# A change to a kernel

A Trainium2 kernel in raw Bass. Each change is traced through the code before it is run; then its result is given, and at the end why.

## The inputs

From the reference program:

~~~python
kernel_name = 'mk_decoder_postln_d1_seqx_r4_5eb078'
~~~

The reference program's inputs, by name, type and shape:

~~~text
x: float32 [4, 1024, 256]
ctx_1024: float32 [4, 154, 256]
L0_attn_omega: float32 [1, 1, 512]
L0_attn_Win: float32 [1024, 256]
L0_attn_Wl: float32 [512, 512]
L0_attn_bl: float32 [512]
L0_attn_Wv: float32 [512, 512]
L0_attn_bv: float32 [512]
L0_attn_Wout: float32 [256, 512]
L0_ffn_w_freq_real: float32 [256, 256]
L0_ffn_w_freq_imag: float32 [256, 256]
L0_ffn_bias: float32 [256]
~~~

## The kernel

This version passes the check below. Parts that the changes do not touch are left out, as marked.

~~~python
import math
from contextlib import ExitStack
import concourse.bass as bass
from concourse import mybir
ALU = mybir.AluOpType
ACT = mybir.ActivationFunctionType
AX = mybir.AxisListType
F32 = mybir.dt.float32
BF16 = mybir.dt.bfloat16
I32 = mybir.dt.int32
P = 128
B, T, D = 4, 1024, 256
DI = 512
KD = D // P
CT = DI // P
L = 32
NCH = 4
GT = L * NCH
NG = T // GT
CB = CT * B
SEG = NCH * CB
# ... lines 22 to 27 left out
def recurrence_block(nc, dram, HG, cst):
    with ExitStack() as ctx:
        def sb(name, shape, dt=F32):
            return ctx.enter_context(nc.sbuf_tensor(name, shape, dt))
        def sem(name):
            return ctx.enter_context(nc.semaphore(name))
        bank = [ctx.enter_context(nc.psum_tensor(f"bank{i}", [P, 512], F32)) for i in range(8)]
        PJ = bank[0:4]
        GR, TI, CQ, CP = bank[4:8]
        win_t = sb("win_t", [P, KD, 2 * DI])
        wc = sb("wc", [P, 2, KD, DI])
        bias = cst["bias"]
        tri = cst["tri"]
        xT = sb("xT", [P, 2, KD, B, GT])
        lam = [sb(f"lam{i}", [P, SEG, L1]) for i in range(2)]
        S = sb("S", [P, SEG, L1])
# ... lines 44 to 47 left out
        keep = sb("keep", [P, CB, L1])
        sz = sb("sz", [P, 2, NTOK])
        E = sb("E", [P, CB, L1])
        H = [sb(f"H{i}", [P, CB, L1]) for i in range(2)]
        gm = sb("gm", [P, NCH, 2, L])
        vc = sb("vc", [P, NCH, 2])
        negc = [sb(f"negc{i}", [P, NCH]) for i in range(2)]
        w = [sb(f"w{i}", [P, NCH]) for i in range(2)]
        N = sb("N", [P, NCH, L])
        Tm = sb("Tm", [P, NCH, L])
        St = sb("St", [P, NCH, L])
# ... lines 59 to 64 stand in the diff
        HGf = HG[:, :, :, :].rearrange("p c b t -> p (c b t)")
        wlv = HGf[:, 0:2 * CT * DI].rearrange("p (w i j) -> p w i j", w=2, i=CT)
        win_x = HGf[:, 2 * CT * DI:2 * CT * DI + CT * D].rearrange("p (i d) -> p i d", i=CT)
        ld = {k: sem("ld_" + k) for k in ("w", "small", "x0", "x1")}
        s_const, s_wc, s_wce, s_slope = sem("s_const"), sem("s_wc"), sem("s_wce"), sem("s_slope")
        pe = {k: sem("pe_" + k) for k in "lzvx"}
        ev = {k: sem("ev_" + k) for k in "lvxz"}
        act_sz = sem("act_sz")
        s_fix = sem("s_fix")
        s_scan, s_gex, s_lam, s_ginv = sem("s_scan"), sem("s_gex"), sem("s_lam"), sem("s_ginv")
        s_u, s_kb, s_nb, s_a, s_rng = sem("s_u"), sem("s_kb"), sem("s_nb"), sem("s_a"), sem("s_rng")
        pe_gram, s_t, pe_y, act_y, pe_t = sem("pe_gram"), sem("s_t"), sem("pe_y"), sem("act_y"), sem("pe_t")
        pe_q, s_qs, pe_p, s_e, s_h, s_g = sem("pe_q"), sem("s_qs"), sem("pe_p"), sem("s_e"), sem("s_h"), sem("s_g")
        xfree = sem("xfree")
        s_flag = sem("s_flag")
# ... lines 80 to 83 left out
        def _(sp_):
            sp_.dma_start(wlv, dram["wlv_t"].rearrange("w (i p) j -> p w i j", p=P)).then_inc(ld["w"], 16)
            sp_.dma_start(win_x, dram["win"][0:DI, :].rearrange("(i p) d -> p i d", p=P)).then_inc(ld["w"], 16)
            sp_.dma_start(win_t[:, :, :], dram["win_t"].rearrange("(k p) n -> p k n", p=P)).then_inc(ld["w"], 16)
            sp_.dma_start(bias[:, :, :], dram["bias"]).then_inc(ld["small"], 16)
            for k in ("tri", "eye", "quad", "last"):
                sp_.dma_start(cst[k][:], dram[k]).then_inc(ld["small"], 16)
            def load_x(g, par):
                for k in range(KD):
                    sp_.dma_start(xT[:, par, k], dram["x_t"][k][:, :, bass.ds(g * GT, GT)]).then_inc(ld[f"x{par}"], 16)
            load_x(0, 0)
            load_x(1, 1)
            with sp_.Fori(1, NG // 2) as pair:
                for par in range(2):
                    sp_.wait_ge(pe["x"], (pair * 2 + (par - 1)) * CT)
                    load_x(pair * 2 + par, par)
        def group_loop(eng, body):
            body(-1, 1, False, True, True)
            with eng.Fori(0, NG // 2 - 1) as pair:
                body(pair * 2, 0, True, True, True)
                body(pair * 2 + 1, 1, True, True, True)
            body(NG - 2, 0, True, True, False)
            body(NG - 1, 1, True, False, False)
        @block.tensor
        def _(te):
            te.wait_ge(ld["w"], 48)
            for j in range(2):
                for m in range(KD):
                    for i in range(CT):
# ... lines 113 to 132 stand in the diff
                for n in range(NCH):
                    for c in range(CT):
                        for b in range(B):
                            s = (n * CT + c) * B + b
# ... lines 137 to 147 stand in the diff
                        last = te.matmul(TI[q, L * n:L * n + L], N[q, n, :], St[q, n, :], start=True, stop=True)
# ... lines 149 to 155 stand in the diff
                        last = te.matmul(TI[q, P + L * n:P + L * n + L], Ym[q, n, :], Tm[q, n, :], start=True, stop=True)
                last.then_inc(pe_t, 1)
            def chain_q(g, par, n):
                te.wait_ge(s_h, NCH * g + n + 1)
                h0 = H[(n + 1) % 2]
                for c in range(CT):
                    for b in range(B):
                        last = te.matmul(CQ[L * b:L * b + L, 0:1], U[par][:, (n * CT + c) * B + b, :],
                                         h0[:, c * B + b, L:L1], start=(c == 0), stop=(c == CT - 1))
                last.then_inc(pe_q, 1)
            def chain_p(g, par, n):
                te.wait_ge(s_qs, NCH * g + n + 1)
# ... lines 168 to 173 stand in the diff
                project("l", 0, 0, c)
            def body(g, par, chain, do_vx, do_zl):
                nxt = 1 - par
                if chain:
                    chain_q(g, par, 0)
                if do_vx:
                    project("v", g + 1, nxt, 0)
                if chain:
                    chain_p(g, par, 0)
                if do_vx:
                    for c in range(1, CT):
                        project("v", g + 1, nxt, c)
                if chain:
                    chain_q(g, par, 1)
                if do_vx:
                    project("x", g + 1, nxt, 0)
                if chain:
                    chain_p(g, par, 1)
                if do_vx:
                    for c in range(1, CT):
                        project("x", g + 1, nxt, c)
                if chain:
                    chain_q(g, par, 2)
                if do_zl:
                    project("z", g + 2, par, 0)
                if chain:
                    chain_p(g, par, 2)
                if do_zl:
                    project("z", g + 2, par, 1)
                if do_vx:
                    gram(g + 1, nxt)
                if do_zl:
                    project("z", g + 2, par, 2)
# ... lines 207 to 215 stand in the diff
                    project("l", g + 2, par, 0)
                if chain:
                    chain_p(g, par, 3)
                for lv in range(1, len(LEVELS)):
# ... lines 220 to 228 stand in the diff
        @block.scalar
        def _(act):
            act.wait_ge(s_slope, 2)
            act.activation(sp[:, 1], sp[:, 0], ACT.Exp, scale=-1.0).then_inc(s_slope, 1)
            act.wait_ge(s_slope, 4)
            act.activation(sp[:, 3], sp[:, 2], ACT.Ln).then_inc(s_slope, 1)
            for i in range(4):
# ... lines 236 to 242 stand in the diff
                act.wait_ge(pe["z"], CT * G + c + 1)
                if not (isinstance(G, int) and G == 0 and c < 2):
                    act.wait_ge(ev["z"], CT * G + c - 1)
                act.activation(sz[:, c % 2, :], PJ[c][:, :], ACT.Sigmoid).then_inc(act_sz, 1)
            def evac_l(G, par, c):
                act.wait_ge(pe["l"], CT * G + c + 1)
                act.activation(seg(lam[par], 0, c)[:, :, :, 1:L1], bank_view(c), ACT.Sigmoid,
                               bias=bias[:, 0, c:c + 1]).then_inc(ev["l"], 1)
            def evac_y(G, lv):
                act.wait_ge(pe_y, len(LEVELS) * G + lv + 1)
                act.activation(Ym[:, :, :].rearrange("p n l -> p (n l)"), TI[:, 0:P], ACT.Copy).then_inc(act_y, 1)
# ... lines 254 to 257 left out
            def body(g, par, chain, do_vx, do_zl):
                nxt = 1 - par
                G = g + 1
                if do_vx:
                    if chain:
                        act.wait_ge(s_h, NCH * g + 1)
                    for c in range(CT):
                        act.wait_ge(pe["v"], CT * G + c + 1)
                        act.activation(seg(V[nxt], 0, c), bank_view(c), ACT.Identity,
                                       bias=bias[:, 1, c:c + 1]).then_inc(ev["v"], 1)
                    act.wait_ge(s_scan, NCH * (G + 1))
                    for c in range(CT):
                        act.activation(seg(U[nxt], 0, c), seg(S, 0, c)[:, :, :, 0:L], ACT.Exp,
                                       scale=slope[:, 0, c:c + 1]).then_inc(s_gex, 1)
                    for c in range(CT):
                        lc = seg(lam[nxt], 0, c)[:, :, :, 1:L1]
                        act.activation(lc, lc, ACT.Exp, scale=slope[:, 0, c:c + 1]).then_inc(s_lam, 1)
                    act.wait_ge(s_gex, CT * (G + 1))
                    for c in range(CT):
                        sc = seg(S, 0, c)
                        act.activation(sc, sc, ACT.Exp, scale=slope[:, 1, c:c + 1]).then_inc(s_ginv, 1)
                    for c in range(CT):
                        act.wait_ge(pe["x"], CT * G + c + 1)
                        act.activation(seg(X[nxt], 0, c), bank_view(c), ACT.Copy).then_inc(ev["x"], 1)
                if do_zl:
# ... lines 283 to 285 left out
                if do_vx:
                    evac_y(G, 0)
                if do_zl:
# ... lines 289 to 291 left out
                    evac_l(g + 2, par, 0)
                for lv in range(1, len(LEVELS)):
                    if do_vx:
                        evac_y(G, lv)
                    if do_zl:
                        evac_l(g + 2, par, lv)
# ... lines 298 to 309 stand in the diff
            dve.wait_ge(s_slope, 1)
            dve.tensor_tensor(sp[:, 0], om, sp[:, 4], ALU.max).then_inc(s_slope, 1)
            dve.wait_ge(s_slope, 3)
            dve.tensor_scalar(sp[:, 2], sp[:, 1], 1.0, None, ALU.add).then_inc(s_slope, 1)
            dve.wait_ge(s_slope, 5)
            steps = [
                lambda: dve.tensor_scalar(sp[:, 4], sp[:, 2], 1.0, None, ALU.subtract),
                lambda: dve.tensor_scalar(sp[:, 5], sp[:, 4], 0.0, None, ALU.is_equal),
                lambda: dve.tensor_tensor(sp[:, 4], sp[:, 4], sp[:, 5], ALU.add),
                lambda: dve.reciprocal(sp[:, 6], sp[:, 4]),
                lambda: dve.tensor_tensor(sp[:, 3], sp[:, 3], sp[:, 6], ALU.mult),
                lambda: dve.tensor_tensor(sp[:, 3], sp[:, 3], sp[:, 5], ALU.add),
                lambda: dve.tensor_tensor(sp[:, 3], sp[:, 3], sp[:, 1], ALU.mult),
                lambda: dve.scalar_tensor_tensor(sp[:, 7], om, 0.0, sp[:, 3], ALU.max, ALU.add),
                lambda: dve.tensor_scalar(slope[:, 0], sp[:, 7], -8.0, None, ALU.mult),
                lambda: dve.tensor_scalar(slope[:, 1], sp[:, 7], 8.0, None, ALU.mult),
# ... lines 326 to 329 left out
            def mul_z(G, c):
                dve.wait_ge(act_sz, CT * G + c + 1)
                out = HG[:, c, :, bass.ds(G * GT, GT)]
                dve.tensor_tensor(out, PJ[c][:, :].rearrange("p (b t) -> p b t", b=B),
# ... lines 334 to 336 left out
            def prefix(G, par):
                dve.wait_ge(ev["l"], CT * (G + 1))
                if isinstance(G, int) and G == 0:
                    dve.memset(lam[par][:, 0:CB, 1:2], 0.0).then_inc(s_fix, 1)
# ... lines 341 to 343 left out
                for n in range(NCH):
                    dve.tensor_tensor_scan(flat(S, n), keep[:, :, :].rearrange("p s l -> p (s l)"), flat(lam[par], n),
                                           0.0, ALU.mult, ALU.add).then_inc(s_scan, 1)
            def make_u(G, par):
                dve.wait_ge(ev["v"], CT * (G + 1))
                if isinstance(G, int) and G == 0:
                    dve.memset(V[par][:, 0:CB, 0:1], 0.0).then_inc(s_fix, 1)
                    dve.wait_ge(s_fix, 2)
                dve.wait_ge(s_gex, CT * (G + 1))
                dve.tensor_tensor(U[par][:, :, :], U[par][:, :, :], V[par][:, :, :], ALU.mult).then_inc(s_u, 1)
            def make_k(G, par):
                dve.wait_ge(s_ginv, CT * (G + 1))
                if not (isinstance(G, int) and G == 0):
# ... lines 357 to 362 stand in the diff
            def make_b(G, par):
                dve.wait_ge(ev["x"], CT * (G + 1))
                if isinstance(G, int) and G == 0:
                    dve.tensor_copy(H[1][:, :, L], X[0][:, 0:CB, 0]).then_inc(s_h, 1)
                    dve.wait_ge(s_h, 1)
                dve.scalar_tensor_tensor(X[par][:, :, :], lam[par][:, :, 1:L1], 1.0, X[par][:, :, :],
                                         ALU.subtract, ALU.mult).then_inc(s_nb, 1)
                dve.wait_ge(s_nb, G + 1)
                dve.tensor_tensor(KB[:, :, 1, :], X[par][:, :, :], S[:, :, 1:L1], ALU.mult).then_inc(s_kb, 1)
            def mask(k):
                return tri[:, k, :].unsqueeze(1).broadcast_to([P, NCH, L])
            def t_start(G, par):
# ... lines 375 to 380 left out
                dve.tensor_reduce(vc[:, :, :], gm[:, :, :, :], AX.X, ALU.add).then_inc(s_t, 1)
# ... lines 382 to 397 left out
                dve.tensor_tensor(Tm[:, :, :], Tm[:, :, :], mask(0), ALU.add).then_inc(s_t, 1)
                dve.wait_ge(s_t, base + 9)
                dve.transpose(St[:, :, :], Tm[:, :, :]).then_inc(s_t, 1)
                dve.wait_ge(s_t, base + 10)
            def level(G, par, lv):
                base = TOPS * G + TSTART + 3 * lv
                dve.wait_ge(pe_t, len(LEVELS) * G + lv + 1)
                R = TI[:, P:2 * P].rearrange("p (n l) -> p n l", n=NCH)
                dve.tensor_tensor(gm[:, :, 0, :], R, mask(3 + lv), ALU.mult).then_inc(s_t, 1)
                dve.wait_ge(s_t, base + 1)
                dve.tensor_tensor(Tm[:, :, :], Tm[:, :, :], gm[:, :, 0, :], ALU.add).then_inc(s_t, 1)
                dve.wait_ge(s_t, base + 2)
                if lv < len(LEVELS) - 1:
                    dve.transpose(St[:, :, :], Tm[:, :, :]).then_inc(s_t, 1)
                    dve.wait_ge(s_t, base + 3)
                else:
                    for b in range(B):
                        q = slice(L * b, L * b + L)
                        dve.transpose(Sd[par][q, :, b, :], Tm[q, :, :]).then_inc(s_t, 1)
                    dve.wait_ge(s_t, base + 2 + B)
            def chain(g, par, n):
# ... lines 419 to 421 left out
                dve.tensor_copy(E[:, :, 0:1], h0[:, :, L:L1]).then_inc(s_e, 1)
# ... lines 423 to 427 left out
                dve.tensor_tensor(E[:, :, 1:L1].rearrange("p (c b) l -> p c b l", c=CT),
# ... lines 429 to 431 left out
                dve.tensor_tensor(E[:, :, 1:L1], E[:, :, 1:L1], X[par][:, s0:s0 + CB, :], ALU.subtract).then_inc(s_e, 1)
                dve.wait_ge(s_e, 3 * q + 3)
                dve.tensor_tensor_scan(h1[:, :, :].rearrange("p s l -> p (s l)"), flat(lam[par], n),
                                       E[:, :, :].rearrange("p s l -> p (s l)"), 0.0, ALU.mult, ALU.add).then_inc(s_h, 1)
# ... lines 436 to 440 left out
            for c in range(CT):
                mul_z(0, c)
            def body(g, par, do_chain, do_vx, do_zl):
                nxt = 1 - par
                if do_chain:
# ... lines 446 to 459 stand in the diff
                if do_vx:
                    t_start(g + 1, nxt)
                if do_zl:
                    mul_z(g + 2, 2)
                    mul_z(g + 2, 3)
                if do_vx:
                    level(g + 1, nxt, 0)
                if do_chain:
                    chain(g, par, 3)
                if do_vx:
                    for lv in range(1, len(LEVELS)):
                        level(g + 1, nxt, lv)
# ... lines 472 to 478 left out
def general_recurrence_block(nc, dram, HG, cst):
    with ExitStack() as ctx:
        def sb(name, shape, dt=F32):
            return ctx.enter_context(nc.sbuf_tensor(name, shape, dt))
        def sem(name):
            return ctx.enter_context(nc.semaphore(name))
        bank = [ctx.enter_context(nc.psum_tensor(f"g_bank{i}", [P, 512], F32)) for i in range(8)]
        PJ, PC, SUM = bank[0:4], bank[4:6], bank[6]
        win_t = sb("g_win_t", [P, KD, 2 * DI])
        win_x = sb("g_win_x", [P, CT, D])
        wlv = sb("g_wlv", [P, 2, CT, DI])
        wc = sb("g_wc", [P, 2, KD, DI])
        xg = sb("g_x", [P, KD, B, GT])
        lam = sb("g_lam", [P, CB, GT])
# ... lines 493 to 500 left out
        s = {k: sem("g_" + k) for k in ("w", "x", "wc", "wce", "init", "pj", "sig", "ev", "lam", "evz", "fix", "nb",
# ... lines 502 to 513 left out
        def _(sp):
            def program():
                sp.dma_start(wlv[:], dram["wlv_t"].rearrange("w (i p) j -> p w i j", p=P)).then_inc(s["w"], 16)
                sp.dma_start(win_x[:], dram["win"][0:DI, :].rearrange("(i p) d -> p i d", p=P)).then_inc(s["w"], 16)
                sp.dma_start(win_t[:], dram["win_t"].rearrange("(k p) n -> p k n", p=P)).then_inc(s["w"], 16)
                def body(g, first):
                    if not first:
                        sp.wait_ge(s["pj"], 4 * CT * g)
                    for k in range(KD):
                        src = dram["x_t"][k][:, :, bass.ds(g * GT, GT)]
                        sp.dma_start(xg[:, k], src).then_inc(s["x"], 16)
                groups(sp, body)
            when_flagged(sp, program)
        @block.tensor
        def _(te):
            def program():
                te.wait_ge(s["w"], 48)
                for j in range(2):
                    for m in range(KD):
                        for i in range(CT):
                            last = te.matmul(PJ[2 * j + m][:, :], win_x[:, i, m * P:(m + 1) * P], wlv[:, j, i, :],
                                             start=(i == 0), stop=(i == CT - 1))
                        last.then_inc(s["wc"], 1)
                te.wait_ge(s["wce"], 4)
                te.wait_ge(s["init"], 2)
                def body(g, first):
                    te.wait_ge(s["x"], (g + 1) * (16 * KD))
                    if not first:
                        te.wait_ge(s["done"], g)
                    for n in range(4 * CT):
                        kind, c = n // CT, n % CT
# ... lines 545 to 550 left out
                        for k in range(KD):
                            if kind in (0, 2):
                                lhs = wc[:, kind // 2, k, c * P:(c + 1) * P]
                            else:
                                o = DI * (kind == 1) + c * P
                                lhs = win_t[:, k, o:o + P]
# ... lines 557 to 564 left out
        def _(act):
            def program():
                for i in range(4):
                    act.wait_ge(s["wc"], i + 1)
                    act.activation(wc[:, i // 2, i % 2, :], PJ[i][:, :], ACT.Copy).then_inc(s["wce"], 1)
                def body(g, first):
                    for n in range(4 * CT):
                        kind, c = n // CT, n % CT
# ... lines 573 to 575 left out
                        if kind == 0:
                            act.activation(lam[:, own, :], flat, ACT.Sigmoid, bias=cst["bias"][:, 0, c:c + 1]).then_inc(s["ev"], 1)
# ... lines 578 to 583 left out
                    for c in range(CT):
                        own = slice(c * B, c * B + B)
                        act.activation(lam[:, own, :], lam[:, own, :], ACT.Exp, scale=cst["slope"][:, 0, c:c + 1]).then_inc(s["lam"], 1)
# ... lines 587 to 589 left out
        def _(dve):
            def program():
# ... lines 592 to 594 left out
                def body(g, first):
                    for c in range(CT):
                        dve.wait_ge(s["sig"], g * CT + (c + 1))
                        hz = HG[:, c, :, bass.ds(g * GT, GT)]
                        dve.tensor_tensor(hz, hz, PJ[c][:, :].rearrange("p (b t) -> p b t", b=B), ALU.mult).then_inc(s["evz"], 1)
                    dve.wait_ge(s["evz"], (g + 1) * CT)
                    dve.wait_ge(s["ev"], (g + 1) * (3 * CT))
                    dve.wait_ge(s["lam"], (g + 1) * CT)
                    if first:
                        dve.memset(lam[:, :, 0:1], 0.0).then_inc(s["fix"], 1)
                        dve.memset(v[:, :, 0:1], 1.0).then_inc(s["fix"], 1)
                        dve.wait_ge(s["fix"], 2)
                    dve.scalar_tensor_tensor(xi[:, :, :], lam[:, :, :], 1.0, xi[:, :, :], ALU.subtract, ALU.mult).then_inc(s["nb"], 1)
                    with dve.Fori(0, GT) as t:
# ... lines 609 to 611 left out
                        lt = lam[:, :, at].rearrange("p s o -> p (s o)")
# ... lines 613 to 616 left out
                        dve.tensor_reduce(sm[:, :, :], SUM[:, 0:2 * CB].rearrange("p (two c b) -> p two b c", two=2, c=CT),
                                          AX.X, ALU.add).then_inc(s["step"], 1)
# ... lines 619 to 626 left out
                        dve.tensor_tensor(h[:, :], h[:, :], u[:, :], ALU.add).then_inc(s["step"], 1)
# ... lines 628 to 640 left out
NI = T // P
NT = B * NI
SR = 154
LANES = 32
CW = T // LANES
STEPS = SR + LANES - 1
PAD = LANES - 1
PITCH = SR + 2 * PAD
REC = CW + 1
BIG = 1e30
EPS = 1e-5
KF = KD
# ... lines 653 to 656 left out
def project_and_distance_block(nc, dram, HG, X1, Zd, cst):
    with ExitStack() as ctx:
        def sb(name, shape, dt=F32):
            return ctx.enter_context(nc.sbuf_tensor(name, shape, dt))
        def sem(name):
            return ctx.enter_context(nc.semaphore(name))
        bank = [ctx.enter_context(nc.psum_tensor(f"b_bank{i}", [P, 512], F32)) for i in range(8)]
        PO, PT, PD, PA, PB = bank[0:2], bank[2:4], bank[4:6], bank[6], bank[7]
        wout = sb("wout", [P, CT, D])
        ctxT = sb("ctxT", [P, KD, B, SR])
        sq = sb("sq", [P, KD, B, SR])
        AA = sb("AA", [P, SR])
        x1T = sb("x1T", [P, KD, B, T])
        st = sb("st", [P, 2, 6])
        mv = sb("mv", [P, NT, 2])
        sd = sb("sd", [P, NT])
        rs = sb("rs", [P, NT])
        ssq = sb("ssq", [P, NT])
        junk = sb("junk", [P, 2, D])
# ... lines 676 to 694 stand in the diff
                if i == 0:
                    te.wait_ge(ld_w, 16)
                if i >= 2:
                    te.wait_ge(s_add, i - 1)
                for c in range(CT):
                    last = te.matmul(PO[i % 2][:, 0:D], token_tile(HG[:, c], i), wout[:, c, :],
                                     start=(c == 0), stop=(c == CT - 1))
                last.then_inc(pe_o, 1)
            def turn(i):
                te.wait_ge(s_x1, i + 1)
                if i >= 2:
                    te.wait_ge(s_x1T, i - 1)
                for k in range(KD):
                    last = te.transpose(PT[i % 2][:, k * P:(k + 1) * P], X1[:, i, k * P:(k + 1) * P], cst["eye"][:, :])
                last.then_inc(pe_tr, 1)
            def norms(t):
                te.wait_ge(s_mb, t + 1)
                for b in range(B):
# ... lines 713 to 731 stand in the diff
                for b in range(B):
                    last = te.matmul(PA[L * b:L * b + L, 0:SR], ones[:, :], sq[:, k, b, :],
# ... lines 734 to 753 stand in the diff
                if 1 <= i <= NT:
                    j = i - 1
                    act.wait_ge(s_x1, j + 1)
# ... lines 757 to 775 stand in the diff
            dve.memset(Zd[:, :, 0:PAD], BIG).then_inc(s_pad, 1)
            dve.memset(Zd[:, :, PAD + SR:PITCH], BIG).then_inc(s_pad, 1)
            dve.memset(cst["eps"][:, :], EPS).then_inc(s_pad, 1)
            dve.wait_ge(ld_c, 16)
            dve.tensor_tensor(sq[:], ctxT[:], ctxT[:], ALU.mult).then_inc(s_sq, 1)
# ... lines 781 to 790 stand in the diff
                    dve.bn_stats(st[:, i % 2, :], X1[:, i, :]).then_inc(s_st, 1)
                    dve.wait_ge(s_st, i + 1)
                    dve.bn_aggr(mv[:, i, :], st[:, i % 2, :]).then_inc(s_mv, 1)
                if 1 <= i <= NT:
                    j = i - 1
                    dve.wait_ge(s_sd, j + 1)
# ... lines 797 to 799 left out
                    dve.tensor_scalar(X1[:, j, :], X1[:, j, :], mv[:, j, 0:1], rs[:, j:j + 1],
                                      ALU.subtract, ALU.mult).then_inc(s_x1, 1)
                if i >= 2 and (i - 2) % B == B - 1 and i - 2 < NT:
                    t = (i - 2) // B
                    dve.wait_ge(s_ssq, B * (t + 1))
                    if t >= 1:
# ... lines 806 to 825 stand in the diff
        def sb(name, shape, dt=F32):
            return ctx.enter_context(nc.sbuf_tensor(name, shape, dt))
        def sem(name):
            return ctx.enter_context(nc.semaphore(name))
        Dof, Rof = 0, STEPS * REC
# ... lines 831 to 837 left out
        PR = 2 * CW
        one_left = sb("one_left", [P, STEPS, PR], BF16)
        up_diag = sb("up_diag", [P, STEPS, PR], BF16)
        G = [sb(f"G{i}", [P, PR], BF16) for i in range(2)]
        Pk = Zd[:, :, :].rearrange("p j i -> p (j i)")[:, 0:STEPS * PR // 2].bitcast(BF16).rearrange("p (k m) -> p k m", m=PR)
# ... lines 843 to 850 left out
        bank = [ctx.enter_context(nc.psum_tensor(f"c_bank{i}", [P, 512], F32)) for i in range(4)]
        tb = [ctx.enter_context(nc.psum_tensor(f"c_tb{i}", [P, 8, P], BF16)) for i in range(4)]
        ld_f, ld_c = sem("c_ld_f"), sem("c_ld_c")
        s_init, s_skew, s_min, s_row, s_edge = (sem("c_" + k) for k in ("init", "skew", "min", "row", "edge"))
        s_ch, s_bw, s_g, s_back, s_path = (sem("c_" + k) for k in ("ch", "bw", "g", "back", "path"))
        s_zq, pe_z, s_pt, s_split, pe_m, s_m, s_cz = (sem("c_" + k) for k in ("zq", "pe_z", "pt", "split", "pe_m", "m", "cz"))
        block = ctx.enter_context(nc.Block())
        REM = SR - P
        @block.sync
        def _(sp):
            for i, k in enumerate(("cos", "sin", "msin")):
                sp.dma_start(trg[i][:, :, :], dram[k].rearrange("(k p) n -> p k n", p=P)).then_inc(ld_f, 16)
            for i, k in enumerate(("w_re", "w_im")):
                sp.dma_start(wri[:, i], dram[k].rearrange("(k p) n -> p k n", p=P)).then_inc(ld_f, 16)
            cr = dram["ctx"].rearrange("b s d -> s b d")
            sp.dma_start(cf[:, :, :], cr[0:P]).then_inc(ld_c, 16)
            sp.wait_ge(s_split, 5)
            sp.dma_start(cf[0:REM], cr[P:SR]).then_inc(ld_c, 16)
        @block.gpsimd
        def _(pool):
            n = 0
            for sl, rows in ((0, P), (1, REM)):
                pool.wait_ge(ld_c, 16 * (sl + 1))
# ... lines 874 to 884 left out
        def _(te):
# ... lines 886 to 906 left out
            for q in range(LANES // 8):
                if q >= 2:
                    te.wait_ge(s_pt, 2 * (q - 1))
                for j in range(8):
                    jb = 8 * q + j
# ... lines 912 to 929 left out
        def _(dve):
# ... lines 931 to 941 left out
            dve.tensor_copy(back[:, :], cst["last"][:, :]).then_inc(s_init, 1)
# ... lines 943 to 947 left out
            for k in range(STEPS):
                m = M[k % 2]
                if k >= 1:
                    dve.wait_ge(s_row, k)
                    dve.stream_shuffle(edge[:, :], R[:, k, CW:REC], shift).then_inc(s_edge, 1)
                    dve.tensor_tensor(m[:, 1:REC], R[:, k, 1:REC], R[:, k, 0:CW], ALU.min).then_inc(s_min, 1)
                    dve.wait_ge(s_edge, k)
                    dve.wait_ge(s_min, k)
                dve.tensor_tensor_scan(R[:, k + 1, :], m[:, :], Dk[:, k, :], edge[:, 0:1],
                                       ALU.min, ALU.add).then_inc(s_row, 1)
# ... lines 958 to 981 left out
            for n in range(STEPS):
# ... lines 983 to 993 left out
                dve.tensor_tensor_scan(Pk[:, k, :], one_left[:, k, :], g[:, :], back[:, 0:1],
                                       ALU.mult, ALU.add).then_inc(s_path, 1)
            dve.wait_ge(s_path, STEPS)
            dst = view(Zq, PAD, (1, STEPS), (PITCH - 1, LANES))
            dve.transpose(dst, view(Pk, PR - 2, (PR, STEPS), (-2, CW))).then_inc(s_zq, 1)
def output_block(nc, dram, X1, PTa, PTb, Cs, Mf, cst):
    REM = SR - P
    with ExitStack() as ctx:
        def sb(name, shape, dt=F32):
            return ctx.enter_context(nc.sbuf_tensor(name, shape, dt))
        def sem(name):
            return ctx.enter_context(nc.semaphore(name))
        bank = [ctx.enter_context(nc.psum_tensor(f"d_bank{i}", [P, 512], F32)) for i in range(6)]
        PE_, PT, PF = bank[0:2], bank[2:4], bank[4:6]
# ... lines 1008 to 1014 left out
        s = {k: sem("d_" + k) for k in ("ld", "pe_x", "add", "st", "mv", "sd", "rs", "x2", "pe_t", "x2T", "pe_f", "xb",
                                        "add2", "st2", "mv2", "sd2", "rs2", "y", "out")}
        block = ctx.enter_context(nc.Block())
        LAG_T, LAG_F, LAG_Y = 3, 5, 7
        @block.sync
        def _(sp):
            sp.dma_start(bias[:, :], dram["ffn_bias"].rearrange("(o d) -> o d", o=1).broadcast_to([P, D])).then_inc(s["ld"], 16)
            ot = dram["out"].rearrange("(b i p) d -> p i b d", b=B, p=P)
            for i in range(NI):
                sp.wait_ge(s["y"], B * (i + 1))
                sp.dma_start(ot[:, i], X1[:, i * B:(i + 1) * B, :]).then_inc(s["out"], 16)
            sp.wait_ge(s["out"], 16 * NI)
        @block.tensor
        def _(te):
            for i in range(NT + LAG_F):
                if i < NT:
                    b, t = i % B, i // B
                    if i >= 2:
                        te.wait_ge(s["add"], i - 1)
                    n = 0
                    for sl, rows, pt in ((0, P, PTa), (1, REM, PTb)):
                        lhs = token_tile(pt[0:rows], i)
# ... lines 1037 to 1057 left out
        def _(pool):
            pool.wait_ge(s["ld"], 16)
            for i in range(NT):
# ... lines 1061 to 1063 left out
                pool.tensor_tensor(xb[:, i % 4, :], X1[:, i, :], bias[:, :], ALU.add).then_inc(s["xb"], 1)
        @block.scalar
        def _(act):
            for i in range(NT + LAG_Y):
                if i < NT:
                    act.wait_ge(s["mv"], i + 1)
                    act.activation(sd[:, 0, i:i + 1], mv[:, 0, i, 1:2], ACT.Sqrt, bias=cst["eps"][:, 0:1]).then_inc(s["sd"], 1)
                if LAG_T <= i < NT + LAG_T:
# ... lines 1072 to 1075 left out
                    act.activation(x2T[:, j % 4].rearrange("p k t -> p (k t)"), PT[j % 2][:, 0:KD * P], ACT.Copy).then_inc(s["x2T"], 1)
                if i >= LAG_Y - 1 and i - LAG_Y + 1 < NT:
                    j = i - LAG_Y + 1
                    act.wait_ge(s["mv2"], j + 1)
                    act.activation(sd[:, 1, j:j + 1], mv[:, 1, j, 1:2], ACT.Sqrt, bias=cst["eps"][:, 0:1]).then_inc(s["sd2"], 1)
        @block.vector
        def _(dve):
            def stats(i, half, m, a, b_, c_):
                slot = 2 * half + i % 2
                dve.wait_ge(s[a], i + 1)
                dve.bn_stats(st[:, slot, :], X1[:, i, :]).then_inc(s[b_], 1)
# ... lines 1087 to 1095 left out
            for i in range(NT + LAG_Y + 1):
                if i < NT:
                    dve.wait_ge(s["pe_x"], i + 1)
                    dve.tensor_tensor(X1[:, i, :], X1[:, i, :], PE_[i % 2][:, 0:D], ALU.add).then_inc(s["add"], 1)
# ... lines 1100 to 1102 left out
                if i >= LAG_Y - 1 and i - LAG_Y + 1 < NT:
# ... lines 1104 to 1107 left out
                    dve.tensor_tensor(X1[:, j, :], xb[:, j % 4, :], PF[j % 2][:, 0:D], ALU.add).then_inc(s["add2"], 1)
# ... lines 1109 to 1111 left out
def build_program(nc, dram):
    with ExitStack() as ctx:
        HG = ctx.enter_context(nc.sbuf_tensor("HG", [P, CT, B, T], F32))
        cst = {"tri": ctx.enter_context(nc.sbuf_tensor("tri", [P, 8, L], F32)),
               "eye": ctx.enter_context(nc.sbuf_tensor("eye", [P, P], F32)),
               "quad": ctx.enter_context(nc.sbuf_tensor("quad", [P, 4], F32)),
               "last": ctx.enter_context(nc.sbuf_tensor("last", [P, 1], F32)),
               "bias": ctx.enter_context(nc.sbuf_tensor("bias", [P, 3, CT], F32)),
               "slope": ctx.enter_context(nc.sbuf_tensor("slope", [P, 2, CT], F32)),
               "flag": ctx.enter_context(nc.sbuf_tensor("flag", [1, 1], I32)),
               "eps": ctx.enter_context(nc.sbuf_tensor("eps", [P, 1], F32))}
        recurrence_block(nc, dram, HG, cst)
        general_recurrence_block(nc, dram, HG, cst)
        X1 = ctx.enter_context(nc.sbuf_tensor("x_all", [P, NT, D], F32))
        Zd = ctx.enter_context(nc.sbuf_tensor("Zd", [P, LANES, PITCH], F32))
# ... lines 1127 to 1144 left out
def transform_tables():
    import numpy as np
    n = np.arange(D)
    turn = 2 * np.pi * (np.outer(n, n) % D) / D
# ... lines 1149 to 1157 left out
def kernel(x, ctx_1024, L0_attn_omega, L0_attn_Win, L0_attn_Wl, L0_attn_bl, L0_attn_Wv, L0_attn_bv, L0_attn_Wout,
# ... lines 1159 to 1182 left out
    ins, dram = {}, {}
    for name, a in arrays.items():
        a = np.ascontiguousarray(a)
        ins["in_" + name] = a
        dram[name] = nc.dram_tensor("in_" + name, a.shape, mybir.dt.from_np(a.dtype), kind="ExternalInput").ap()
    dram["out"] = nc.dram_tensor("out_y", (B * T, D), F32, kind="ExternalOutput").ap()
# ... lines 1189 to 1191 left out
~~~

## The check

Each version is built for the chip and then run in the instruction-level simulator with its race detector on. The run must end, and the outputs must be finite and agree with the reference within bounds. A version can fail by a data race, a semaphore race, a deadlock, NaN or inf, wrong values, a read of memory that it has not written, or a refusal by the build. The simulator fills memory that was never written with NaN and refuses most reads of bytes that still belong to an earlier tile. The race detector takes semaphore waits and drains, with what follows from them, as order. Queue order serves between TensorE's matmuls and transposes, except in the row-tile case below; on another engine it does not order a compute instruction's write after an earlier compute instruction's read, whatever the distance. It also counts as data races, when nothing orders them, two engines on one PSUM bank and 32-partition quadrant, reads included; two matmuls from different row tiles of one tiling mode into one bank and quadrant; and two Pool instructions in which different Q7 cores both read or both write the same 16 partitions, the cores being counted from each operand's start partition. A wait on an engine's compute instruction covers its earlier compute instructions. Most reads of SBUF or PSUM bytes last written under another tensor's name are refused, padding included.

## Change 1, to the kernel above

~~~diff
--- before.py
+++ after.py
@@ -59,6 +59,7 @@
         Ym = sb("Ym", [P, NCH, L])
         Sd = [sb(f"Sd{i}", [P, NCH, B, L]) for i in range(2)]
         qs = sb("qs", [P, 1])
+        idle = sb("idle", [P, L], BF16)
         rng = sb("rng", [P, NG])
         sp = sb("sp", [P, 8, CT])
         slope = cst["slope"]
@@ -113,20 +114,25 @@
                         last = te.matmul(PJ[2 * j + m][:, :], win_x[:, i, m * P:(m + 1) * P], wlv[:, j, i, :],
                                          start=(i == 0), stop=(i == CT - 1))
                     last.then_inc(s_wc, 1)
-            def project(kind, G, par, c):
+            def multiply(kind, par, c, k):
+                if kind in "lv":
+                    lhs = wc[:, 0 if kind == "l" else 1, k, c * P:(c + 1) * P]
+                else:
+                    o = DI * (kind == "z") + c * P
+                    lhs = win_t[:, k, o:o + P]
+                return te.matmul(PJ[c][:, :], lhs, xT[:, par, k, :, :], start=(k == 0), stop=(k == KD - 1))
+            def project(kind, G, par, c, halves=(0, 1)):
+                if halves == (1,):
+                    multiply(kind, par, c, 1).then_inc(pe[kind], 1)
+                    return
                 before = {"l": ("z", 0), "v": ("l", 0), "x": ("v", 0), "z": ("x", 1)}[kind]
                 if not (kind == "z" and isinstance(G, int) and G == 0):
                     te.wait_ge(ev[before[0]], CT * (G - before[1]) + c + 1)
                 if kind == "z" and c == 0:
                     te.wait_ge(ld[f"x{par}"], (G - par + 2) * (8 * KD))
-                for k in range(KD):
-                    if kind in "lv":
-                        lhs = wc[:, 0 if kind == "l" else 1, k, c * P:(c + 1) * P]
-                    else:
-                        o = DI * (kind == "z") + c * P
-                        lhs = win_t[:, k, o:o + P]
-                    last = te.matmul(PJ[c][:, :], lhs, xT[:, par, k, :, :], start=(k == 0), stop=(k == KD - 1))
-                last.then_inc(pe[kind], 1)
+                multiply(kind, par, c, 0)
+                if halves == (0, 1):
+                    multiply(kind, par, c, 1).then_inc(pe[kind], 1)
             def gram(G, par):
                 te.wait_ge(s_kb, 2 * (G + 1))
                 te.wait_ge(s_u, G + 1)
@@ -137,11 +143,11 @@
                             last = te.matmul(GR[L * b:L * b + L, 2 * L * n:2 * L * (n + 1)], U[par][:, s, :],
                                              KB[:, s, :, :], start=(c == 0), stop=(c == CT - 1))
                 last.then_inc(pe_gram, 1)
-            def carry(t):
-                te.matmul(TI[0:L, 2 * P:2 * P + 1], t[:, 0, :], t[:, 0, 0:1], start=True, stop=True)
+            def carry():
+                te.matmul(TI[0:L, 2 * P:2 * P + 1], idle[:, 0:L], idle[:, 0:1], start=True, stop=True)
             def level_y(G, lv):
                 te.wait_ge(s_t, TOPS * G + TSTART + 3 * lv)
-                carry(St)
+                carry()
                 for n in range(NCH):
                     for b in range(B):
                         q = slice(L * b, L * b + L)
@@ -149,7 +155,7 @@
                 last.then_inc(pe_y, 1)
             def level_t(G, lv):
                 te.wait_ge(act_y, len(LEVELS) * G + lv + 1)
-                carry(Ym)
+                carry()
                 for n in range(NCH):
                     for b in range(B):
                         q = slice(L * b, L * b + L)
@@ -168,6 +174,7 @@
                 te.matmul(CP[:, 0:P], qs[:, 0:1].broadcast_to([P, P]), Sd[par][:, n, :, :],
                           start=True, stop=True).then_inc(pe_p, 1)
             te.wait_ge(s_wce, 4)
+            te.wait_ge(s_const, 9)
             for c in range(CT):
                 project("z", 0, 0, c)
             for c in range(CT):
@@ -207,9 +214,11 @@
                 if do_vx:
                     level_y(g + 1, 0)
                 if do_zl:
-                    project("z", g + 2, par, 3)
+                    project("z", g + 2, par, 3, (0,))
                 if do_vx:
                     level_t(g + 1, 0)
+                if do_zl:
+                    project("z", g + 2, par, 3, (1,))
                 if chain:
                     chain_q(g, par, 3)
                 if do_zl:
@@ -220,9 +229,11 @@
                     if do_vx:
                         level_y(g + 1, lv)
                     if do_zl:
-                        project("l", g + 2, par, lv)
+                        project("l", g + 2, par, lv, (0,))
                     if do_vx:
                         level_t(g + 1, lv)
+                    if do_zl:
+                        project("l", g + 2, par, lv, (1,))
             group_loop(te, body)
             te.wait_ge(s_flag, 2)
             te.matmul(CQ[0:1, 1:2], rng[:, 1:2], keep[:, 0, 1:2], start=True, stop=True).then_inc(s_flag, 1)
@@ -236,7 +247,7 @@
                 act.wait_ge(s_wc, i + 1)
                 act.activation(wc[:, i // 2, i % 2, :], PJ[i][:, :], ACT.Copy).then_inc(s_wce, 1)
             act.wait_ge(ld["small"], 80)
-            act.wait_ge(s_const, 8)
+            act.wait_ge(s_const, 9)
             def bank_view(c):
                 return PJ[c][:, :].rearrange("p (b n l) -> p b n l", b=B, n=NCH)
             def evac_z(G, c):
@@ -298,12 +309,12 @@
             group_loop(act, body)
         @block.vector
         def _(dve):
-            consts = [(lam[0], 0.0), (lam[1], 0.0), (S, 0.0), (keep, 1.0), (E, 0.0), (Sd[0], 0.0), (Sd[1], 0.0)]
+            consts = [(lam[0], 0.0), (lam[1], 0.0), (S, 0.0), (keep, 1.0), (E, 0.0), (Sd[0], 0.0), (Sd[1], 0.0), (idle, 0.0)]
             for i, (t, val) in enumerate(consts):
                 dve.memset(t[:], val).then_inc(s_const, 1)
             dve.wait_ge(s_const, len(consts))
             dve.memset(keep[:, :, 0:1], 0.0).then_inc(s_const, 1)
-            dve.wait_ge(s_const, 8)
+            dve.wait_ge(s_const, 9)
             dve.wait_ge(ld["small"], 80)
             om = bias[:, 2, :]
             dve.tensor_scalar(sp[:, 4], om, -1.0, None, ALU.mult).then_inc(s_slope, 1)
@@ -357,6 +368,7 @@
                     dve.wait_ge(pe_gram, G)
                 dve.tensor_tensor(KB[:, :, 0, :], V[par][:, :, :], S[:, :, 0:L], ALU.mult).then_inc(s_kb, 1)
                 dve.tensor_reduce(rng[:, bass.ds(G, 1)], S[:, :, L], AX.X, ALU.max).then_inc(s_rng, 1)
+            def make_a(G, par):
                 dve.wait_ge(s_lam, CT * (G + 1))
                 dve.wait_ge(s_kb, 2 * G + 1)
                 dve.tensor_tensor(V[par][:, :, :], V[par][:, :, :], lam[par][:, :, 1:L1], ALU.mult).then_inc(s_a, 1)
@@ -446,14 +458,16 @@
                     chain(g, par, 0)
                 if do_vx:
                     prefix(g + 1, nxt)
-                    make_u(g + 1, nxt)
                 if do_chain:
                     chain(g, par, 1)
                 if do_vx:
+                    make_u(g + 1, nxt)
                     make_k(g + 1, nxt)
-                    make_b(g + 1, nxt)
                 if do_chain:
                     chain(g, par, 2)
+                if do_vx:
+                    make_b(g + 1, nxt)
+                    make_a(g + 1, nxt)
                 if do_zl:
                     mul_z(g + 2, 0)
                     mul_z(g + 2, 1)
@@ -676,19 +690,21 @@
         mb = sb("mb", [P, B, 4])
         bb = sb("bb", [P, LANES])
         ones = sb("ones", [P, L])
-        ld_w, ld_x, ld_c = sem("b_ld_w"), sem("b_ld_x"), sem("b_ld_c")
+        ld_w, ld_c = sem("b_ld_w"), sem("b_ld_c")
+        ld_x = [sem(f"b_ld_x{i}") for i in range(NI)]
         s_sq, s_one, pe_aa, s_aa = sem("b_sq"), sem("b_one"), sem("pe_aa"), sem("s_aa")
         pe_o, s_add, s_st, s_mv, s_sd, s_rs, s_x1 = (sem("b_" + k) for k in ("pe_o", "add", "st", "mv", "sd", "rs", "x1"))
         s_ssq, pe_tr, s_x1T, s_mb, pe_bb, s_bb = (sem("b_" + k) for k in ("ssq", "pe_tr", "x1T", "mb", "pe_bb", "bb"))
         pe_d, s_d2, s_cl, s_zd, s_pad = (sem("b_" + k) for k in ("pe_d", "d2", "cl", "zd", "pad"))
         block = ctx.enter_context(nc.Block())
+        LAG_T, LAG_D, LAG_Z = 3, 7, 8
         @block.sync
         def _(sp):
+            sp.dma_start(ctxT[:, :, :, :], dram["ctx_t"].rearrange("k p b s -> p k b s")).then_inc(ld_c, 16)
             sp.dma_start(wout[:, :, :], dram["wout_t"].rearrange("(c p) d -> p c d", p=P)).then_inc(ld_w, 16)
             xt = dram["x_tok"].rearrange("(b i p) d -> p i b d", b=B, p=P)
             for i in range(NI):
-                sp.dma_start(X1[:, i * B:(i + 1) * B, :], xt[:, i]).then_inc(ld_x, 16)
-            sp.dma_start(ctxT[:, :, :, :], dram["ctx_t"].rearrange("k p b s -> p k b s")).then_inc(ld_c, 16)
+                sp.dma_start(X1[:, i * B:(i + 1) * B, :], xt[:, i]).then_inc(ld_x[i], 16)
         @block.tensor
         def _(te):
             def attention_out(i):
@@ -713,19 +729,17 @@
                     last = te.matmul(PB[L * b:L * b + L, 4 * t:4 * t + 4], cst["tri"][:, 0, :], mb[:, b, :],
                                      start=True, stop=True)
                 last.then_inc(pe_bb, 1)
-            def distances(t):
-                te.wait_ge(s_x1T, B * (t + 1))
-                for h in range(2):
-                    pair = 2 * t + h
-                    if pair >= 2:
-                        te.wait_ge(s_d2, 2 * (pair - 1))
-                    for s in range(2):
-                        j0 = (2 * pair + s) * CW
-                        for k in range(KD):
-                            for b in range(B):
-                                last = te.matmul(PD[h][L * b:L * b + L, s * SR:(s + 1) * SR], x1T[:, k, b, j0:j0 + CW],
-                                                 ctxT[:, k, b, :], start=(k == 0), stop=(k == KD - 1))
-                    last.then_inc(pe_d, 1)
+            def distances(jb):
+                if jb % B == 0:
+                    te.wait_ge(s_x1T, jb + B)
+                if jb >= 2:
+                    te.wait_ge(s_d2, jb - 1)
+                for k in range(KD):
+                    for b in range(B):
+                        last = te.matmul(PD[jb % 2][L * b:L * b + L, 0:SR],
+                                         x1T[:, k, b, jb * CW:(jb + 1) * CW], ctxT[:, k, b, :],
+                                         start=(k == 0), stop=(k == KD - 1))
+                last.then_inc(pe_d, 1)
             te.wait_ge(s_one, 1)
             te.wait_ge(s_sq, 1)
             for k in range(KD):
@@ -734,20 +748,21 @@
                                      start=(k == 0), stop=(k == KD - 1))
             last.then_inc(pe_aa, 1)
             te.wait_ge(s_sq, 2)
-            for i in range(NT + 3):
+            for i in range(NT + LAG_D):
                 if i < NT:
                     attention_out(i)
-                if 3 <= i:
-                    turn(i - 3)
-                    if i % B == 2:
-                        norms((i - 3) // B)
-                        distances((i - 3) // B)
+                if LAG_T <= i < NT + LAG_T:
+                    turn(i - LAG_T)
+                if i % B == 2 and B <= i < NT + B:
+                    norms(i // B - 1)
+                if i >= LAG_D:
+                    distances(i - LAG_D)
         @block.scalar
         def _(act):
             act.wait_ge(s_pad, 3)
             act.wait_ge(pe_aa, 1)
             act.activation(AA[:, :], PA[:, 0:SR], ACT.Copy).then_inc(s_aa, 1)
-            for i in range(NT + 3):
+            for i in range(NT + LAG_Z + 1):
                 if i < NT:
                     act.wait_ge(s_mv, i + 1)
                     act.activation(sd[:, i:i + 1], mv[:, i, 1:2], ACT.Sqrt, bias=cst["eps"][:, 0:1]).then_inc(s_sd, 1)
@@ -757,19 +772,17 @@
                     if j >= 2:
                         act.wait_ge(s_ssq, j - 1)
                     act.activation(junk[:, j % 2, :], X1[:, j, :], ACT.Square, accum_out=ssq[:, j:j + 1]).then_inc(s_ssq, 1)
-                if 3 <= i:
-                    j = i - 3
+                if LAG_T <= i < NT + LAG_T:
+                    j = i - LAG_T
                     act.wait_ge(pe_tr, j + 1)
                     out = x1T[:, :, j % B, (j // B) * P:(j // B + 1) * P]
                     act.activation(out, PT[j % 2][:, 0:KD * P].rearrange("p (k t) -> p k t", k=KD),
                                    ACT.Copy).then_inc(s_x1T, 1)
-                    if i % B == 2:
-                        t = j // B
-                        for h in range(2):
-                            pair = 2 * t + h
-                            act.wait_ge(s_cl, pair + 1)
-                            z = Zd[:, 2 * pair:2 * pair + 2, PAD:PAD + SR]
-                            act.activation(z, z, ACT.Sqrt).then_inc(s_zd, 1)
+                if i > LAG_Z and (i - LAG_Z) % 2 == 0:
+                    pair = (i - LAG_Z) // 2 - 1
+                    act.wait_ge(s_cl, pair + 1)
+                    z = Zd[:, 2 * pair:2 * pair + 2, PAD:PAD + SR]
+                    act.activation(z, z, ACT.Sqrt).then_inc(s_zd, 1)
         @block.vector
         def _(dve):
             dve.memset(ones[:, :], 1.0).then_inc(s_one, 1)
@@ -781,10 +794,10 @@
             dve.wait_ge(s_sq, 1)
             dve.tensor_scalar(ctxT[:], ctxT[:], -2.0, None, ALU.mult).then_inc(s_sq, 1)
             dve.wait_ge(s_aa, 1)
-            for i in range(NT + 4):
+            for i in range(NT + LAG_Z):
                 if i < NT:
                     if i % B == 0:
-                        dve.wait_ge(ld_x, 16 * (i // B + 1))
+                        dve.wait_ge(ld_x[i // B], 16)
                     dve.wait_ge(pe_o, i + 1)
                     dve.tensor_tensor(X1[:, i, :], X1[:, i, :], PO[i % 2][:, 0:D], ALU.add).then_inc(s_add, 1)
                     dve.wait_ge(s_add, i + 1)
@@ -806,20 +819,19 @@
                         dve.wait_ge(pe_bb, t)
                     dve.tensor_tensor(mb[:, :, :], ssq[:, B * t:B * t + B].unsqueeze(2).broadcast_to([P, B, 4]),
                                       cst["quad"][:, :].unsqueeze(1).broadcast_to([P, B, 4]), ALU.mult).then_inc(s_mb, 1)
-                if i >= 4 and (i - 4) % B == B - 1:
-                    t = (i - 4) // B
+                if i % B == 2 and B < i < NT + B:
+                    t = i // B - 1
                     dve.wait_ge(pe_bb, t + 1)
                     dve.tensor_copy(bb[:, 4 * t:4 * t + 4], PB[:, 4 * t:4 * t + 4]).then_inc(s_bb, 1)
                     dve.wait_ge(s_bb, t + 1)
-                    for h in range(2):
-                        pair = 2 * t + h
-                        dve.wait_ge(pe_d, pair + 1)
-                        for s in range(2):
-                            jb = 2 * pair + s
-                            dve.scalar_tensor_tensor(Zd[:, jb, PAD:PAD + SR], PD[h][:, s * SR:(s + 1) * SR],
-                                                     bb[:, jb:jb + 1], AA[:, :], ALU.add, ALU.add).then_inc(s_d2, 1)
-                        dve.wait_ge(s_d2, 2 * (pair + 1))
-                        z = Zd[:, 2 * pair:2 * pair + 2, PAD:PAD + SR]
+                if i >= LAG_Z:
+                    jb = i - LAG_Z
+                    dve.wait_ge(pe_d, jb + 1)
+                    dve.scalar_tensor_tensor(Zd[:, jb, PAD:PAD + SR], PD[jb % 2][:, 0:SR],
+                                             bb[:, jb:jb + 1], AA[:, :], ALU.add, ALU.add).then_inc(s_d2, 1)
+                    if jb % 2 == 1:
+                        dve.wait_ge(s_d2, jb + 1)
+                        z = Zd[:, jb - 1:jb + 1, PAD:PAD + SR]
                         dve.tensor_scalar(z, z, 0.0, None, ALU.max).then_inc(s_cl, 1)
 def alignment_block(nc, dram, HG, Zd, PTa, PTb, Cs, Mf, cst):
     with ExitStack() as ctx:
~~~

### Trace

1. Hunks in order.
- New SBUF `idle` [128, 32] bf16.
- `project` split into `multiply` halves k=0 and k=1 on PJ[c].
- `carry()` reads `idle`, writes TI[0:32, 256:257].
- `level_y`, `level_t` call it.
- PE waits `s_const` 9.
- z c=3 and l lv=1..3: half 1 moves behind `level_t`.
- ACT waits `s_const` 9; DVE memsets `idle`, waits 9.
- `make_a` cut from `make_k`; DVE order becomes chain0, prefix, chain1, make_u, make_k, chain2, make_b, make_a.
- Block b: `ld_x` becomes 8 semaphores; ctxT is loaded first; lags 3, 7, 8.
- `distances(jb)` writes PD[jb%2][:, 0:154]; PE, ACT, DVE loops re-timed; `s_d2`, `pe_d`, `s_cl`, `s_zd`, `s_bb` touched.

2. `s_const`: 8 memsets plus the `keep` column give 9. All three waits ask 9, one engine increments. `idle` is written under its own name before PE's `te.wait_ge(s_const, 9)`. The carry is bf16 [128,32] by bf16 [128,1] into fp32 PSUM, legal. Value 0, column 256, which no printed reader takes (evac_y reads 0:128, level reads 128:256).

3. Does the carry's `start=True` break a group? It clears bits in TI quadrant 0 only; TI matmuls are all `start=True, stop=True`. The open split group lives in PJ[c], another bank. Between half 0 and half 1 stand only `level_t` matmuls into TI, so PJ bits survive and half 1 accumulates.

4. Does the carry collide with readers of TI? In `level_y`, `s_t >= TOPS*G+TSTART+3*lv` follows DVE's read `R` of the previous level (increment base+1 precedes base+3). In `level_t`, `act_y` follows evac_y's read. Both closed by those waits.

5. Row tiles. `level_y` and `level_t` matmuls run with K=32 at rows 32b into TI quadrant b. The carry runs with K=128, M=32, same tile shape as before, only dtype differs. New adjacency: `level_t` (32-row tiles, TI), then half 1 (full array, PJ), then carry, then `level_y`. Different banks for PJ against TI; quadrant b is always written from row tile b. No pair of different row tiles in one mode meets in one bank and quadrant.

6. Half 1 has no waits; half 0 carries them: `ev[before]` frees PJ[c]. `pe[kind]` still rises once per (G,c), after half 1. Readers of PJ[c] wait on `pe`. xT reload waits `pe["x"]`, which comes later in PE order than z and l of the same group. Closed.

7. Deadlock from delaying z3 behind `level_t(0)`? `level_t(0)` needs `act_y` from evac_y(G,0). ACT order: a `do_zl` block (283-285, left out), evac_y(G,0), a second `do_zl` block (289-291, left out) ending in evac_l 0. If evac_z(3) stood before evac_y(0), ACT would wait on `pe["z"]` while PE waits on `act_y`. Those lines are left out. The printed old order put z3 after `level_y(0)`, and l(lv) is evacuated after evac_y(lv), which suits the split: evac_y(lv), PE level_t, half 1, evac_l(lv). DVE: mul_z 3 precedes level(0); it needs act_sz 3, which needs half 1, which needs only `act_y`. No printed cycle.

8. DVE reorder, counts. `s_kb`: make_k gives 2G+1, make_b gives 2G+2, same order. `make_a` waits `s_kb >= 2G+1` (read of V by make_k) and `s_lam`. Does anything order `make_a`'s write of V after `make_u`'s read of V? The wait on make_k's increment covers earlier DVE instructions. `make_b` reads lam after ACT's Exp: before, `s_lam` was waited inside make_k ahead of make_b. Now `make_b` runs `scalar_tensor_tensor(X, lam[par][:, :, 1:L1], ...)` ahead of `make_a`'s `s_lam` wait. Its own wait is `ev["x"] >= CT*(G+1)`; on ACT the x copies follow the lam Exps, and make_k waited `s_ginv`, also later on ACT than `s_lam`. A wait on an engine's compute instruction covers its earlier compute instructions. Closed.

9. Deadlock in the reorder? ACT waits `s_scan` (prefix, before chain1). chain1 needs PE chain_q/p(1), with project x0 between them; x0 needs `ev["v"]`, already given. chain2 now precedes make_b: PE chain_q(2) follows x1..3 (need `ev["v"]`); then `project("z", g+2, par, 0)` needs `ev["x"]`, from ACT after `s_ginv`, with no DVE dependence beyond `s_scan`. chain_p(2) follows. gram needs `s_kb` 2(G+1), after chain2 on DVE; chain_p(2) precedes gram on PE. Fine. Does ACT's in-place Exp of S meet DVE? Unchanged waits `s_ginv`. make_u at G=0 still sees `s_fix` order prefix, make_u. The G=0 H[1] copy: body g=-1 has no chain.

10. Block b loads: each `ld_x[i]` gets one DMA, waits 16. Seven more semaphores, small.

11. PE timing. turn(j) at i=j+3; norms(t) at i=4t+6 (i=6..34; `i < 36`), 8 calls. distances(jb) at i=jb+7, jb=0..31. jb=0 waits `s_x1T` 4: turn(3) at i=6, done. jb=28 waits 32: turn(31) at i=34, distances at i=35. jb 1..3 are covered by the earlier wait; columns jb*32 lie in block jb//4. norms(0) needs `s_mb` 1: DVE at i=5, after `s_ssq` 4 (ACT i=4).

12. PD reuse: jb waits `s_d2 >= jb-1`, the read of jb-2, same bank. DVE gives it at its i=jb+6, which needs `pe_o` up to attention_out(jb+6), already issued. Groups in PD: four quadrants, k=0 start then k=1, independent per quadrant. DVE read of jb at i=jb+8 waits `pe_d` jb+1. PE writes jb+1 in the other bank.

13. PB: DVE copy t at i=4t+6 waits `pe_bb` t+1; PE norms(t) at its i=6 needs turn(3), `s_x1` 4 (DVE i=4), `s_x1T` 2. No cycle. Does norms(t+1) write PB during the copy t? It waits `s_mb` t+2, issued at DVE i=4t+9, later than the copy, so covered. `bb[:, jb]`: jb=0 read at i=8, written i=6; jb=4 read i=12, written i=10; jb=28 read i=36, written i=34; `s_bb` waited.

14. Clamp: odd jb waits `s_d2` jb+1, `s_cl` reaches 16. ACT pair p at i=2p+10, i up to 40, p=0..15, waits `s_cl` p+1 from DVE i=2p+9. That needs `s_sd` from ACT at most i=2p+8, `s_mv` own, `pe_d` from PE i=2p+8 (turn 2p+5, `s_x1T` from ACT earlier). PE i=2p+9 attention_out precedes, needing ACT only up to smaller i. DVE loop ends i=39, jb=31.

15. No fault follows from the printed lines. The riskiest new access is `make_b`'s read of lam ahead of the `s_lam` wait, closed by `dve.wait_ge(ev["x"], CT * (G + 1))`. Residual risk is the unseen ACT order of step 7. The version should pass.

Verdict before the run: it passes the check (chance of passing: 82 in 100).

### Result

The version passed the check.

## Why change 1 passed

A near version failed with a data race:

~~~text
PsumBankConflict: PSUM bank conflict (core 0): DVE READ(b_bank4) and the earlier PE WRITE(b_bank4) both use PSUM bank 4, partitions 0-31, and nothing orders them: the earlier instruction is PE instruction #2490 and engine DVE is only synchronized with PE instructions through #2483.
Prior Instruction I-3456 :  PE Matmult out=[dt.float32@b_bank4_set+154:[[512, 32], [1, 154]]] in=[dt.float32@ctxT_set+616:[[1232, 128], [1, 154]], dt.float32@x1T_set+4128:[[8192, 128], [1, 32]]] start_tensor_calc=False stop_tensor_calc=True tile_size=(128, 32) tile_position=(0, 0) 
[cut]
~~~

From that version to this one:

~~~diff
--- before.py
+++ after.py
@@ -733,10 +733,9 @@
                 if jb % B == 0:
                     te.wait_ge(s_x1T, jb + B)
-                if jb >= 4 and jb % 2 == 0:
-                    te.wait_ge(s_d2, jb - 2)
-                s = jb % 2
+                if jb >= 2:
+                    te.wait_ge(s_d2, jb - 1)
                 for k in range(KD):
                     for b in range(B):
-                        last = te.matmul(PD[jb // 2 % 2][L * b:L * b + L, s * SR:(s + 1) * SR],
+                        last = te.matmul(PD[jb % 2][L * b:L * b + L, 0:SR],
                                          x1T[:, k, b, jb * CW:(jb + 1) * CW], ctxT[:, k, b, :],
                                          start=(k == 0), stop=(k == KD - 1))
@@ -829,5 +828,5 @@
                     jb = i - LAG_Z
                     dve.wait_ge(pe_d, jb + 1)
-                    dve.scalar_tensor_tensor(Zd[:, jb, PAD:PAD + SR], PD[jb // 2 % 2][:, jb % 2 * SR:(jb % 2 + 1) * SR],
+                    dve.scalar_tensor_tensor(Zd[:, jb, PAD:PAD + SR], PD[jb % 2][:, 0:SR],
                                              bb[:, jb:jb + 1], AA[:, :], ALU.add, ALU.add).then_inc(s_d2, 1)
                     if jb % 2 == 1:
~~~

The tightest place is the reuse of PD in `distances(jb)`. DVE reads jb behind `dve.wait_ge(pe_d, jb + 1)`, which covers PE only up to the end of distances(jb), while PE goes on to jb+1. `PD[jb % 2]` puts jb+1 in the other bank. `te.wait_ge(s_d2, jb - 1)` holds the next write into a bank until DVE has read jb-2 from it.

The near version used `PD[jb // 2 % 2]` with `s = jb % 2`, so jb 0 and 1 shared b_bank4, at columns 0:154 and 154:308. The message names a PE write at `b_bank4_set+154` from `x1T_set+4128`. That offset is 4096 + 32, so k=1, b=0, jb=1. The DVE read is that of jb=0, since every later read of PD waits `pe_d` 2 or more, which covers this write. It is ordered only through #2483 while the write is #2490.

The rule comes from the message and from the Trainium skill, "PSUM — Partial Sum Buffer": two engines on one bank and quadrant collide even on disjoint columns, with wrong data on the chip.

The kernel before the change also packed two blocks per bank. There `pe_d` rose once per pair, after both blocks, and PE waited `s_d2 >= 2 * (pair - 1)` before reuse.

The trace in hindsight. Step 12 decided it: separate banks for jb and jb+1, and `s_d2 >= jb-1` before reuse. The numbers of step 14 hold on recount. Step 7 rested on left-out ACT lines; the run ended, so no cycle formed there. Step 15 named `make_b`'s read of lam as riskiest, while the near version broke at the PD banks.

To carry over. When a loop that fills PSUM is re-timed so that the reader waits per block instead of per group, check that the block PE writes next lies in another bank or quadrant than the block being read; disjoint columns of one bank do not separate two engines.
